# A change to a kernel

A Trainium2 kernel in Tile for eight cores. Each change is traced through the code before it is run; then its result is given, and at the end why.

## The inputs

From the reference program:

~~~python
kernel_name = 'mk_recurrent_d1_jaxref_r8_e1f749'
~~~

The reference program's inputs, by name, type and shape, before any split over the cores:

~~~text
L0_attn_hidden_states: bfloat16 [4, 256, 512]
L0_attn_in_proj_w: bfloat16 [18560, 512]
L0_attn_conv_w: bfloat16 [10240, 1, 4]
L0_attn_conv_b: bfloat16 [10240]
L0_attn_dt_bias: bfloat16 [128]
L0_attn_D: bfloat16 [128]
L0_attn_norm_w: bfloat16 [8192]
L0_attn_out_proj_w: bfloat16 [512, 8192]
L0_ffn_gate_w: bfloat16 [16, 512]
L0_ffn_u: bfloat16 [896, 512]
L0_ffn_g: bfloat16 [896, 512]
L0_ffn_d: bfloat16 [512, 896]
~~~

## The kernel

This version passes the check below.

~~~python
import numpy as np
import concourse.bass as bass
import concourse.tile as tile
from concourse import mybir
BF = mybir.dt.bfloat16
F16 = mybir.dt.float16
F32 = mybir.dt.float32
ACT = mybir.ActivationFunctionType
ALU = mybir.AluOpType
AX = mybir.AxisListType
ENG = mybir.EngineType
PSUM = bass.MemoryType.PSUM
EPS = 1e-5
GROUPS = [list(range(8))]
def input_shard_spec():
    c8 = ("core_a", "core_b", "hbm")
    return {
        "L0_attn_dt_bias": (c8,),
        "L0_attn_D": (c8,),
        "L0_attn_norm_w": (c8,),
        "L0_attn_out_proj_w": (None, c8),
        "L0_ffn_u": (c8, None),
        "L0_ffn_g": (c8, None),
        "L0_ffn_d": (None, c8),
    }
def kernel(tc, ins, outs):
    nc = tc.nc
    out = outs[0]
    X = ins["L0_attn_hidden_states"][:, :, :].rearrange("b s h -> (b s) h")
    W = ins["L0_attn_in_proj_w"]
    CW = ins["L0_attn_conv_w"][:, :, :].rearrange("c o k -> c (o k)")
    CB_ = ins["L0_attn_conv_b"]
    V, S, G, T = nc.vector, nc.scalar, nc.gpsimd, nc.tensor
    import ml_dtypes
    bf = ml_dtypes.bfloat16
    p = np.arange(128)
    NPK = 224 + 32 + 112 + 16 + 40 + 32
    pack = np.zeros((8, 128, NPK), bf)
    for c in range(8):
        pack[c, :, 0:224] = ((np.arange(224)[None, :] - 96) > (p % 32)[:, None]).astype(bf)
        ni = np.zeros((128, 32), np.float32)
        ni[p, p % 32] = -float(2 ** 24)
        pack[c, :, 224:256] = ni.astype(bf)
        for e in range(2):
            pack[c, 2 * c + e, 256 + e * 56:256 + (e + 1) * 56] = 1.0
        d64 = np.zeros((128, 16), np.float16)
        d64[p, p % 16] = 64.0
        pack[c, :, 368:384] = d64.view(bf)
        f = np.zeros((128, 20), np.float32)
        f[:, 0] = -(16 * c + (p % 16) + 1) / 64.0
        f[:, 1] = -(((p // 16) % 2).astype(np.float32))
        f[:, 2:18] = 16 - np.arange(16)
        pack[c, :, 384:424] = f.view(bf)
        pack[c, :, 424:456] = (ni != 0).astype(bf)
    pack_d = nc.inline_tensor(pack.reshape(8 * 128, NPK), name="packc")
    ident_d = nc.inline_tensor(np.eye(128).astype(bf), name="identc")
    from contextlib import ExitStack
    es = ExitStack()
    with es:
        cp = es.enter_context(tc.sbuf_pool(name="const", bufs=1))
        wa = es.enter_context(tc.sbuf_pool(name="worka", bufs=2))
        def sb(shape, dt, name):
            return cp.tile(shape, dt, name=name)
        wk = es.enter_context(tc.sbuf_pool(name="late", bufs=2))
        ees = ExitStack()
        ep = ees.enter_context(tc.sbuf_pool(name="early", bufs=1))
        mm = es.enter_context(tc.tile_pool(name="mm", bufs=2, space=PSUM))
        cy = es.enter_context(tc.tile_pool(name="cy", bufs=2, space=PSUM))
        sgp = es.enter_context(tc.tile_pool(name="sg", bufs=1, space=PSUM))
        rot = [0]
        def etile(shape, dt, name):
            r = rot[0] % 4
            rot[0] += 1
            return sgp.tile(shape, dt, name=name, tag="seg%d" % r)
        man = ExitStack()
        man.enter_context(tc.manual_schedule(engines={ENG.Activation, ENG.PE, ENG.SP, ENG.DVE}))
        def eb(shape, dt, name):
            return ep.tile(shape, dt, name=name)
        wke = ees.enter_context(tc.sbuf_pool(name="earlyw", bufs=2))
        S.preload_act_table_set("natural_log_exp_and_others")
        xt = eb([128, 8, 512], BF, "xt")
        xv = X.rearrange("(t p) h -> p t h", p=128)
        ident = sb([128, 128], BF, "ident")
        nc.sync.dma_start(out=xt[:, 0:2, :], in_=xv[:, 0:2, :])
        S.dma_start(out=ident[:], in_=ident_d[:, :])
        pid = nc.partition_id()
        dn = eb([128, 4, 112], BF, "dn")
        pk = sb([128, NPK], BF, "pk")
        cw = sb([128, 10, 4], BF, "cw")
        rows = eb([18, 128], BF, "rows")
        dtb = sb([128, 1], BF, "dtb")
        Db = sb([128, 16], BF, "Db")
        xo = sb([128, 8, 64], BF, "xo")
        g1 = bass.ds(pid, 1)
        dtT = eb([128, 4, 16], BF, "dtT")
        WT = sb([128, 4, 19 * 128], BF, "WT")
        xrT = eb([128, 4, 1024], BF, "xrT")
        uT = sb([128, 4, 112], BF, "uT")
        gT = sb([128, 4, 112], BF, "gT")
        gwT = sb([128, 4, 16], BF, "gwT")
        WoT = sb([128, 8, 512], BF, "WoT")
        def wload(i, n, r0, gs, r1=0):
            src = W[bass.ds(pid * gs + (r0 + r1), n), :]
            nc.sync.dma_start_transpose(out=WT[:, :, 128 * i:128 * i + n], in_=src)
        nc.sync.dma_start_transpose(out=dtT[:], in_=W[bass.ds(pid * 16 + 18432, 16), :])
        S.dma_start(out=xt[:, 2:4, :], in_=xv[:, 2:4, :])
        S.dma_start(out=xt[:, 4:8, :], in_=xv[:, 4:8, :])
        wload(0, 128, 16384, 128)
        wload(1, 128, 17408, 128)
        wload(2, 256, 8192, 1024)
        wload(4, 256, 8192, 1024, 256)
        wload(6, 512, 8192, 1024, 512)
        wload(10, 512, 0, 1024)
        wload(14, 512, 0, 1024, 512)
        with tc.manual_schedule(engines={ENG.Pool}):
            G.dma_start(out=pk[:], in_=pack_d[bass.ds(pid * 128, 128), :])
            G.dma_start(out=dtb[:], in_=ins["L0_attn_dt_bias"][:].unsqueeze(0).to_broadcast([8, 16]).unsqueeze(2))
            G.dma_start(out=cw[:, 0:2, :], in_=CW[8192:10240, :].rearrange("(t g p) k -> g p t k", t=2, g=8)[g1])
            G.dma_start(out=cw[:, 2:10, :], in_=CW[0:8192, :].rearrange("(g t p) k -> g p t k", g=8, t=8)[g1])
            G.dma_start(out=rows[0:2, :], in_=CB_[8192:10240].rearrange("(t g p) -> g t p", t=2, g=8)[g1])
            G.dma_start(out=rows[2:10, :], in_=CB_[0:8192].rearrange("(g t p) -> g t p", g=8, t=8)[g1])
            G.dma_start(out=rows[10:18, :], in_=ins["L0_attn_norm_w"][:].rearrange("(t p) -> t p", p=128))
            G.dma_start(out=dn[:], in_=ins["L0_ffn_d"][:, :].rearrange("(t p) k -> p t k", p=128))
            G.dma_start(out=Db[:], in_=ins["L0_attn_D"][:].unsqueeze(0).to_broadcast([128, 16]))
        zst = pk[:, 0:224]
        nit = pk[:, 224:256]
        es_t = pk[0:16, 256:368]
        d64t = pk[:, 368:384].bitcast(F16)
        av = pk[:, 384:424].bitcast(F32)
        rank_t = av[:, 2:18]
        eye32 = pk[:, 424:456]
        ones_c = sb([128, 128], BF, "ones_c")
        V.memset(ones_c[:], 1.0)
        mhalf = sb([128, 1], F32, "mhalf")
        V.memset(mhalf[:], -0.5)
        DI = sb([128, 16, 128], BF, "DI")
        wst = sb([128, 4, 10, 32], BF, "wst")
        Ks = sb([128, 4, 2590], BF, "Ks")
        dpool = es.enter_context(tc.tile_pool(name="bounce", bufs=2, space=bass.MemoryType.DRAM))
        xc = sb([128, 8, 256], BF, "xc")
        G.affine_select(out=DI[:], in_=Db[:].unsqueeze(2).to_broadcast([128, 16, 128]),
                        pattern=[[0, 16], [1, 128]], compare_op=ALU.is_equal, fill=0.0, base=0, channel_multiplier=-1)
        G.dma_start(out=xo[:], in_=xv[:, :, bass.ds(pid * 64, 64)])
        Pps = [sb([128, 10, 259], BF, "Pp%d" % z) for z in range(2)]
        for z in range(2):
            V.memset(Pps[z][:, :, 0:3], 0.0)
        xnT = sb([128, 4, 1024], BF, "xnT")
        st6 = sb([128, 8, 6], F32, "st6")
        mv = sb([128, 8, 2], F32, "mv")
        lnr = sb([128, 8], F32, "lnr")
        lnb = sb([128, 8], F32, "lnb")
        def cpy(eng, o, i):
            if eng == "v":
                V.tensor_copy(o, i)
            elif eng == "g":
                G.tensor_copy(o, i)
            else:
                S.copy(o, i)
        def ln_stats(t0, t1):
            for t in range(t0, t1):
                V.bn_stats(out=st6[:, t, :], in_=xt[:, t, :])
            for t in range(t0, t1):
                V.bn_aggr(out=mv[:, t, :], in_=st6[:, t, :])
        def ln_rs(t0, t1):
            n = t1 - t0
            ve = wke.tile([128, 8], F32, name="ve", tag="ve", bufs=3)
            V.tensor_scalar(ve[:, 0:n], mv[:, t0:t1, 1], EPS, None, ALU.add)
            S.activation(ve[:, 0:n], ve[:, 0:n], ACT.Ln)
            S.activation(lnr[:, t0:t1], ve[:, 0:n], ACT.Exp, scale=-0.5)
        def ln_b(t0, t1):
            V.scalar_tensor_tensor(lnb[:, t0:t1], mv[:, t0:t1, 0], -1.0, lnr[:, t0:t1], ALU.mult, ALU.mult)
        his = {}
        def ln_hi(t):
            hi = wke.tile([128, 2, 512], BF, name="hi", tag="hi", bufs=4)
            for j in range(2):
                V.tensor_scalar(hi[:, j, :], xt[:, t + j, :], lnr[:, t + j:t + j + 1], lnb[:, t + j:t + j + 1], ALU.mult, ALU.add)
            his[t] = hi
        def ln_t(t, eng):
            ttrans(his[t][:], xnT, t, eng)
        def ttrans(src, dst, t, eng):
            ps = etile([128, 4, 256], BF, "tp")
            for k in range(4):
                for j in range(2):
                    T.transpose(ps[:, k, 128 * j:128 * j + 128], src[:, j, 128 * k:128 * k + 128], ident[:])
            cpy(eng, dst[:, :, 128 * t:128 * t + 256], ps[:])
        sgs, xtok, bct = {}, {}, {}
        def inproj(b, i0, ps):
            for c in range(2):
                for k in range(4):
                    T.matmul(ps[:, c, :], lhsT=WT[:, k, 128 * (i0 + c):128 * (i0 + c) + 128],
                             rhs=xnT[:, k, 256 * b:256 * b + 256],
                             start=(c == 0 and k == 0), stop=(c == 1 and k == 3), skip_group_check=True)
        def a_in(b, i0, eng="v"):
            ps = mm.tile([128, 2, 256], F32, name="ip", tag="mm")
            inproj(b, i0, ps)
            cpy(eng, Pps[b % 2][:, i0:i0 + 2, 3:259], ps[:])
        bns = {}
        def a_ksw(b, i0, i1):
            n = 259 * (i1 - i0)
            dr = dpool.tile([128, n], BF, name="bn%d" % i0, tag="bn%d" % i0)
            sv = Pps[b % 2][:].rearrange("p i t -> p (i t)")
            nc.sync.dma_start(out=dr[:], in_=sv[:, 259 * i0:259 * i1])
            bns[b, i0] = dr
        def a_ks(b, i0, i1):
            a_ksw(b, i0, i1)
            a_ksr(b, i0, i1)
        def a_ksr(b, i0, i1):
            n = 259 * (i1 - i0)
            dr = bns[b, i0]
            rv = dr[:].rearrange("(g c) n -> c g n", g=4)
            for k in range(4):
                nc.sync.dma_start(out=Ks[32 * k:32 * k + 32, :, 259 * i0:259 * i1 - 3], in_=rv[:, :, k:n - 3 + k])
        def a_conv(b, i0):
            ps = etile([128, 2, 256], F32, "cv")
            for c in range(2):
                for g in range(4):
                    T.matmul(ps[32 * g:32 * g + 32, c, :], lhsT=wst[:, g, i0 + c, :], rhs=Ks[:, g, 259 * (i0 + c):259 * (i0 + c) + 256],
                             start=(c == 0), stop=(c == 1), skip_group_check=True)
            if i0 == 0:
                bct[b] = wa.tile([128, 2, 256], BF, name="bct", tag="bct")
            for c in range(2):
                o = bct[b][:, c, :] if i0 == 0 else xc[:, i0 - 2 + c, :]
                S.activation(o, ps[:, c, :], ACT.Silu, bias=cbf[:, i0 + c:i0 + c + 1])
        def a_xt(b, ch, eng):
            ps = etile([128, 8, 128], BF, "xtp") if b >= 2 else cy.tile([128, 8, 128], BF, name="xtp", tag="cy")
            for i in range(8):
                T.transpose(ps[:, i, :], xc[:, i, 128 * ch:128 * ch + 128], ident[:])
            xtok[b, ch] = wa.tile([128, 1024], BF, name="xtok", tag="xtok%d" % ch)
            cpy(eng, xtok[b, ch][:], ps[:].rearrange("p i c -> p (i c)"))
        def conv_w():
            ps = cy.tile([128, 4, 10], F32, name="cws", tag="cy")
            for k in range(4):
                for g in range(4):
                    T.matmul(ps[32 * k:32 * k + 32, g, :], lhsT=ident[:, 32 * g:32 * g + 32], rhs=cw[:, :, k],
                             start=(g == 0), stop=(g == 3), skip_group_check=True)
            cws = eb([128, 4, 10], BF, "cws")
            V.tensor_copy(cws[:], ps[:])
            G.tensor_tensor(wst[:], cws[:].unsqueeze(3).to_broadcast([128, 4, 10, 32]),
                            eye32.unsqueeze(1).unsqueeze(1).to_broadcast([128, 4, 10, 32]), ALU.mult)
            ps = cy.tile([128, 18], BF, name="rwt", tag="cy")
            T.transpose(ps[:], rows[:], ident[0:18, 0:18])
            V.tensor_copy(cbf[:], ps[:])
        def a_gate(b, i0):
            if i0 == 0:
                sgs[b] = wa.tile([128, 8, 256], BF, name="sgt", tag="sgt")
            ps = mm.tile([128, 2, 256], F32, name="ig", tag="mm")
            inproj(b, 10 + i0, ps)
            S.activation(sgs[b][:, i0:i0 + 2, :], ps[:], ACT.Silu)
        dtr = eb([128, 1024], F32, "dtr")
        dtbf = sb([128, 1], F32, "dtbf")
        csS = sb([128, 1024], F16, "csS")
        vS = sb([128, 1024], F16, "vS")
        def dt_mm(c0, c1):
            ps = mm.tile([128, 512], F32, name="dtp", tag="mm")
            for k in range(4):
                T.matmul(ps[:, 0:c1 - c0], lhsT=WT[:, k, 18 * 128:19 * 128], rhs=xnT[:, k, c0:c1], start=(k == 0), stop=(k == 3))
            S.activation(dtr[:, c0:c1], ps[:, 0:c1 - c0], ACT.Identity, bias=dtbf[:, 0:1])
        t1 = eb([128, 1024], F32, "t1")
        dtc = eb([128, 1024], F32, "dtc")
        hi16 = eb([128, 1024], F16, "hi16")
        def dt_chain_a(c0, c1):
            s = slice(c0, c1)
            S.activation(t1[:, s], dtr[:, s], ACT.Abs)
            S.activation(t1[:, s], t1[:, s], ACT.Exp, scale=-1.0)
            S.activation(t1[:, s], t1[:, s], ACT.Ln, bias=1.0)
        def dt_chain_m(c0, c1):
            s = slice(c0, c1)
            V.scalar_tensor_tensor(dtc[:, s], dtr[:, s], 0.0, t1[:, s], ALU.max, ALU.add)
            V.tensor_scalar(dtc[:, s], dtc[:, s], 0.001, 100.0, ALU.max, ALU.min)
        def dt_chain_m2(c0, c1):
            s = slice(c0, c1)
            S.activation(t1[:, s], dtc[:, s], ACT.Ln)
            V.tensor_scalar(dtr[:, s], dtc[:, s], av[:, 0:1], None, ALU.mult)
        def dt_chain_b(c0, c1, E):
            cs = dtc
            s = slice(c0, c1)
            for z in range(c0, c1, 128):
                V.tensor_tensor_scan(cs[:, z:z + 128], ones_c[:], dtr[:, z:z + 128], 0.0, ALU.mult, ALU.add)
            if E is V:
                V.tensor_copy(hi16[:, s], cs[:, s])
                V.scalar_tensor_tensor(csS[:, s], hi16[:, s], av[:, 1:2], cs[:, s], ALU.mult, ALU.add)
                V.scalar_tensor_tensor(dtr[:, s], t1[:, s], 1.0 / 64.0, cs[:, s], ALU.mult, ALU.subtract)
                V.tensor_copy(hi16[:, s], dtr[:, s])
                V.scalar_tensor_tensor(vS[:, s], hi16[:, s], av[:, 1:2], dtr[:, s], ALU.mult, ALU.add)
            else:
                G.tensor_scalar(t1[:, s], t1[:, s], 1.0 / 64.0, None, ALU.mult)
                G.tensor_scalar(hi16[:, s], cs[:, s], av[:, 1:2], None, ALU.mult)
                G.tensor_tensor(csS[:, s], hi16[:, s], cs[:, s], ALU.add)
                G.tensor_tensor(dtr[:, s], t1[:, s], cs[:, s], ALU.subtract)
                G.tensor_scalar(hi16[:, s], dtr[:, s], av[:, 1:2], None, ALU.mult)
                G.tensor_tensor(vS[:, s], hi16[:, s], dtr[:, s], ALU.add)
        dT = sb([112, 512], BF, "dT")
        def ffn_w():
            ps = etile([112, 4, 128], BF, "td")
            for k in range(4):
                T.transpose(ps[:, k, :], dn[:, k, :], ident[:])
            V.tensor_copy(dT[:].rearrange("p (k f) -> p k f", k=4), ps[:])
        st = {}
        bc = lambda a: a[:].unsqueeze(2).to_broadcast([128, 8, 16])
        rk = rank_t.unsqueeze(1).to_broadcast([128, 8, 16])
        lgs = eb([128, 8, 16], F32, "lgs")
        gsum = eb([128, 16], F32, "gsum")
        wrT = sb([16, 8, 128], BF, "wrT")
        wr = sb([128, 8, 16], BF, "wr")
        def argtop(lt, nm):
            m = sb([128, 8], F32, "m" + nm)
            V.tensor_reduce(m[:], lt[:], AX.X, ALU.max)
            oh = eb([128, 8, 16], F32, "oh" + nm)
            V.tensor_tensor(oh[:], lt[:], bc(m), ALU.is_equal)
            V.tensor_tensor(oh[:], oh[:], rk, ALU.mult)
            k = sb([128, 8], F32, "k" + nm)
            V.tensor_reduce(k[:], oh[:], AX.X, ALU.max)
            V.tensor_tensor(oh[:], oh[:], bc(k), ALU.is_equal)
            return m, oh
        def router_a():
            lg = cy.tile([128, 9, 16], F32, name="lg", tag="cy")
            for k in range(4):
                T.matmul(lg[:, 8, :], lhsT=ones_c[:], rhs=gwT[:, k, :], start=(k == 0), stop=False, skip_group_check=True)
            for t in range(8):
                for k in range(4):
                    T.matmul(lg[:, t, :], lhsT=xrT[:, k, 128 * t:128 * t + 128], rhs=gwT[:, k, :],
                             start=False, stop=(t == 7 and k == 3), skip_group_check=True)
            V.tensor_copy(gsum[:], lg[:, 8, :])
            V.tensor_tensor(lgs[:], mv[:, :, 0].unsqueeze(2).to_broadcast([128, 8, 16]), gsum[:].unsqueeze(1).to_broadcast([128, 8, 16]), ALU.mult)
            V.tensor_tensor(lgs[:], lg[:, 0:8, :], lgs[:], ALU.subtract)
        def router_b():
            V.tensor_tensor(lgs[:], lgs[:], bc(lnr), ALU.mult)
            m1, oh1 = argtop(lgs, "1")
            st["rt"] = m1, oh1
        def router_b1():
            m1, oh1 = st["rt"]
            lg2 = eb([128, 8, 16], F32, "lg2")
            V.scalar_tensor_tensor(lg2[:], oh1[:], -1e30, lgs[:], ALU.mult, ALU.add)
            m2, oh2 = argtop(lg2, "2")
            e2 = sb([128, 8], F32, "e2")
            V.tensor_tensor(e2[:], m1[:], m2[:], ALU.subtract)
            st["rt"] = e2, oh1, oh2
        def router_b2():
            e2, oh1, oh2 = st["rt"]
            S.activation(e2[:], e2[:], ACT.Tanh, scale=0.5)
            w1 = sb([128, 8], F32, "w1")
            V.tensor_scalar(w1[:], e2[:], 0.5, 0.5, ALU.mult, ALU.add)
            V.tensor_scalar(e2[:], e2[:], -0.5, 0.5, ALU.mult, ALU.add)
            V.tensor_tensor(oh1[:], oh1[:], bc(w1), ALU.mult)
            V.tensor_tensor(oh2[:], oh2[:], bc(e2), ALU.mult)
            V.tensor_tensor(wr[:], oh1[:], oh2[:], ALU.add)
        def router_c():
            ps = etile([16, 8, 128], BF, "twr")
            for t in range(8):
                T.transpose(ps[:, t, :], wr[:, t, :], ident[:])
            V.tensor_copy(wrT[:], ps[:])
        cbf = sb([128, 18], F32, "cbf")
        nwf = cbf[:, 10:18]
        def wout():
            G.tensor_tensor(WoT[:], WoT[:], nwf.unsqueeze(2).to_broadcast([128, 8, 512]), ALU.mult)
        fT = sb([112, 1024], BF, "fT")
        def ffn_h1(hf):
            sl = slice(512 * hf, 512 * hf + 512)
            ps = etile([112, 512], F32, "fg")
            for k in range(4):
                T.matmul(ps[:], lhsT=gT[:, k, :], rhs=xnT[:, k, sl], start=(k == 0), stop=(k == 3))
            S.activation(fT[:, sl], ps[:], ACT.Silu)
            ps2 = etile([112, 512], F32, "fu")
            for k in range(4):
                T.matmul(ps2[:], lhsT=uT[:, k, :], rhs=xnT[:, k, sl], start=(k == 0), stop=(k == 3))
            V.tensor_tensor(fT[:, sl], ps2[:], fT[:, sl], ALU.mult)
        def ffn_h2(hf):
            sl = slice(512 * hf, 512 * hf + 512)
            ps3 = etile([112, 512], F32, "fw")
            T.matmul(ps3[:], lhsT=es_t, rhs=wrT[:].rearrange("p a b -> p (a b)")[:, sl], start=True, stop=True)
            V.tensor_tensor(fT[:, sl], ps3[:], fT[:, sl], ALU.mult)
        def ffn_d(t, eng):
            ps = mm.tile([128, 512], F32, name="fd", tag="mm")
            T.matmul(ps[:], lhsT=fT[:, 128 * t:128 * t + 128], rhs=dT[:], start=True, stop=True)
            cpy(eng, fsend[:, :, t, :], ps[:].rearrange("p (s f) -> p s f", s=8))
        def ffn_x():
            with tc.collective(replica_groups=GROUPS, shared_outs=[frecv[:]], sems=1) as cc:
                (recv,) = cc.sems
                inc = cc.remote_dma_broadcast_einops(
                    frecv[:].rearrange("p r t f -> p r (t f)"), fsend[:].rearrange("p r t f -> p r (t f)"),
                    remote_sem=recv, rearrange="R P S F -> S P R F")
                cc.wait_inc(recv, inc, acquire=[frecv[:]])
        def ffn_sum():
            f4 = xp.tile([128, 4, 8, 64], F32, name="f4", tag="fsx")
            G.tensor_tensor(f4[:], frecv[:, 0:4], frecv[:, 4:8], ALU.add)
            G.tensor_tensor(f4[:, 0:2], f4[:, 0:2], f4[:, 2:4], ALU.add)
            G.tensor_tensor(f4[:, 0], f4[:, 0], f4[:, 1], ALU.add)
            st["fs"] = f4
        def ffn_silu():
            S.activation(gg[:], st["fs"][:, 0], ACT.Silu)
        def s_cb(b):
            bc_t = bct[b]
            cbp = cy.tile([128, 2, 128], F32, name="cbp", tag="cy")
            for ch in range(2):
                T.matmul(cbp[:, ch, :], lhsT=bc_t[:, 0, 128 * ch:128 * ch + 128], rhs=bc_t[:, 1, 128 * ch:128 * ch + 128],
                         start=(ch == 0), stop=(ch == 1), skip_group_check=True)
            cbs = wk.tile([128, 2, 128], BF, name="cbs", tag="cbs")
            V.tensor_copy(cbs[:], cbp[:])
            st["cb", b] = cbs
            btp = cy.tile([128, 128], BF, name="btp", tag="cy")
            T.transpose(btp[:], bc_t[:, 0, 0:128], ident[:])
            bt = wk.tile([128, 128], BF, name="bt", tag="bt")
            V.tensor_copy(bt[:], btp[:])
            st["bt", b] = bt
        def s_seg(b, ch, with_v):
            tk = 256 * b + 128 * ch
            if b >= 2:
                nm = ("L%d" if with_v else "Ch%d") % b
                dst = st["pre", nm, ch] if ("pre", nm, ch) in st else xp.tile([128, 16, 128], BF, name=nm, tag="%s_%d" % (nm, ch))
            else:
                dst = wk.tile([128, 16, 128], BF, name="L" if with_v else "Ch", tag="L" if with_v else "Ch", bufs=2 if with_v else 1)
            st["L" if with_v else "Ch", b, ch] = dst
            banks = [sgp.tile([128, 4, 128], F32, name="seg%d" % r, tag="seg%d" % r) for r in range(4)]
            if with_v:
                for r in range(4):
                    T.matmul(banks[r][:], lhsT=vS[32 * r:32 * r + 32, tk:tk + 128],
                             rhs=d64t[32 * r:32 * r + 32, 4 * r:4 * r + 4].unsqueeze(2).to_broadcast([32, 4, 128]),
                             start=True, stop=False, skip_group_check=True)
                for q in range(4):
                    for r in range(4):
                        T.matmul(banks[r][:, :, 32 * q:32 * q + 32], lhsT=zst[32 * r:32 * r + 32, 96 - 32 * q:224 - 32 * q],
                                 rhs=nit[32 * r:32 * r + 32, :].unsqueeze(1).to_broadcast([32, 4, 32]),
                                 start=False, stop=False, skip_group_check=True)
            for hh in range(4):
                for r in range(4):
                    T.matmul(banks[r][:, hh, :],
                             lhsT=d64t[32 * r:32 * r + 32, 4 * r + hh:4 * r + hh + 1].to_broadcast([32, 128]),
                             rhs=csS[32 * r:32 * r + 32, tk:tk + 128],
                             start=(hh == 0 and not with_v), stop=(hh == 3), skip_group_check=True)
            for r in range(4):
                S.activation(dst[:, 4 * r:4 * r + 4, :], banks[r][:], ACT.Exp)
            if with_v and ch == 0 and b != 1:
                st["lw", b] = wk.tile([128, 16], BF, name="lw", tag="lw", bufs=4)
                V.tensor_copy(st["lw", b][:], dst[:, :, 127])
        def s_xs(b):
            if b == 1:
                st["lw", b] = wk.tile([128, 16], BF, name="lw", tag="lw", bufs=4)
                V.tensor_copy(st["lw", b][:], st["L", b, 0][:, :, 127])
            xs = wk.tile([128, 16, 64], BF, name="xs", tag="xs", bufs=1)
            V.tensor_tensor(xs[:], xtok[b, 0][:].rearrange("p (h q) -> p h q", h=16),
                            st["lw", b][:].unsqueeze(2).to_broadcast([128, 16, 64]), ALU.mult)
            st["xs", b] = xs
        def s_state(b):
            prev = wk.tile([128, 1024], BF, name="prev", tag="prev", bufs=1)
            st["prev", b] = prev
            for q in range(2):
                ps = cy.tile([128, 512], F32, name="stp", tag="cy")
                T.matmul(ps[:], lhsT=st["bt", b][:], rhs=st["xs", b][:, 8 * q:8 * q + 8, :].rearrange("p h q -> p (h q)"), start=True, stop=True)
                cpy("s" if b == 1 or (b == 3 and q == 1) else "v", prev[:, 512 * q:512 * q + 512], ps[:])
        def s_lcb(b, ch):
            L = st["L", b, ch]
            V.tensor_tensor(L[:], L[:], st["cb", b][:, ch, :].unsqueeze(1).to_broadcast([128, 16, 128]), ALU.mult)
        def s_di(b, ch, E):
            L = st["L", b, ch]
            E.tensor_tensor(L[:], L[:], DI[:], ALU.add)
        def s_ch(b):
            Ch = st["Ch", b, 1]
            V.tensor_tensor(Ch[:], Ch[:], bct[b][:, 1, 128:256].unsqueeze(1).to_broadcast([128, 16, 128]), ALU.mult)
        def s_y(b, ch, q):
            if q == 0:
                st["yg", b, ch] = wk.tile([128, 8, 128], BF, name="yg", tag="yg%d" % ch)
            yg, xk, L = st["yg", b, ch], xtok[b, ch], st["L", b, ch]
            ps = cy.tile([128, 4, 128], F32, name="yp", tag="cy")
            for i in range(4):
                n = 2 if ch == 0 else 3
                for m in range(1, n):
                    for hb in range(2):
                        h = 8 * q + 2 * i + hb
                        o = ps[64 * hb:64 * hb + 64, i, :]
                        lt = xk[:, 64 * h:64 * h + 64]
                        kw = dict(start=(i == 0 and m == 1), stop=(i == 3 and m == n - 1), skip_group_check=True)
                        if m == 1:
                            T.matmul(o, lhsT=lt, rhs=L[:, h, :], **kw)
                        else:
                            T.matmul(o, lhsT=st["prev", b][:, 64 * h:64 * h + 64], rhs=st["Ch", b, 1][:, h, :], **kw)
            V.tensor_tensor(yg[:, 4 * q:4 * q + 4, :], ps[:], sgs[b][:, 4 * q:4 * q + 4, 128 * ch:128 * ch + 128], ALU.mult)
        def s_sq(b, ch):
            yg = st["yg", b, ch]
            if ch == 0:
                st["rs", b] = wk.tile([128, 2], F32, name="rs", tag="rs")
            sq = wk.tile([128, 8, 128], BF, name="sq", tag="xs" if (b, ch) == (3, 1) else "sq", bufs=1)
            V.tensor_tensor(sq[:], yg[:], yg[:], ALU.mult)
            st["sq", b, ch] = sq
        def s_ss(b, ch):
            ssp = cy.tile([128, 1], F32, name="ssp", tag="cy")
            for i in range(8):
                T.matmul(ssp[:], lhsT=st["sq", b, ch][:, i, :], rhs=ones_c[:, 0:1], start=(i == 0), stop=(i == 7))
            rs = st["rs", b][:, ch:ch + 1]
            V.tensor_scalar(rs, ssp[:], 1.0 / 1024.0, EPS, ALU.mult, ALU.add)
            if b < 3:
                G.tensor_tensor(rs, rs, mhalf[:], ALU.pow)
        def s_rstd(b, sl=slice(0, 2)):
            rs = st["rs", b]
            S.activation(rs[:, sl], rs[:, sl], ACT.Ln)
            S.activation(rs[:, sl], rs[:, sl], ACT.Exp, scale=-0.5)
        def s_send3(ch):
            so = xp.tile([128, 8, 64], BF, name="ssend", tag="ssend3_%d" % ch, bufs=1)
            st["ssend", 3, ch] = so
            opv = st["op", ch]
            rs = st["rs", 3][:, ch:ch + 1]
            S.activation(so[:], opv, ACT.Copy, scale=rs)
        def s_o(b, ch, ev=True):
            op = mm.tile([128, 512], F32, name="op", tag="mm")
            yg = st["yg", b, ch]
            for i in range(8):
                T.matmul(op[:], lhsT=yg[:, i, :], rhs=WoT[:, i, :], start=(i == 0), stop=(i == 7))
            opv = op[:].rearrange("p (s f) -> p s f", s=8)
            if not ev:
                st["op", ch] = opv
                return
            if ch == 0:
                st["ssend", b] = xp.tile([128, 8, 2, 64], BF, name="ssend", tag="ssend%d" % b, bufs=1)
            if b == 2:
                S.activation(st["ssend", b][:, :, ch, :], opv, ACT.Copy, scale=st["rs", b][:, ch:ch + 1])
            else:
                V.tensor_scalar(st["ssend", b][:, :, ch, :], opv, st["rs", b][:, ch:ch + 1], None, ALU.mult)
        OUT = out[:, :, :].rearrange("b s h -> (b s) h")
        def s_x(b, c0=0, n=2):
            rv_t = xp.tile([128, 8, n, 64], BF, name="srecv", tag="srecv%d_%d" % (b, c0), bufs=1)
            with tc.collective(replica_groups=GROUPS, shared_outs=[rv_t[:]], sems=1) as cc:
                (recv,) = cc.sems
                src = st["ssend", b, c0][:] if n == 1 else st["ssend", b][:].rearrange("p r t f -> p r (t f)")
                inc = cc.remote_dma_broadcast_einops(
                    rv_t[:].rearrange("p r t f -> p r (t f)"), src,
                    remote_sem=recv, rearrange="R P S F -> S P R F")
                cc.wait_inc(recv, inc, acquire=[rv_t[:]])
            st["rv", b, c0] = rv_t
        def fin_sum(b, rv_t, og):
            sm = wk.tile([128, 2, 64], F32, name="sm", tag="sm")
            s4 = wk.tile([128, 4, 2, 64], F32, name="s4", tag="s4", bufs=1)
            G.tensor_tensor(s4[:], rv_t[:, 0:4], rv_t[:, 4:8], ALU.add)
            G.tensor_tensor(s4[:, 0:2], s4[:, 0:2], s4[:, 2:4], ALU.add)
            G.tensor_tensor(sm[:], s4[:, 0], s4[:, 1], ALU.add)
            G.tensor_tensor(sm[:], sm[:], gg[:, 2 * b:2 * b + 2, :], ALU.mult)
            G.tensor_tensor(og[:], sm[:], xo[:, 2 * b:2 * b + 2, :], ALU.add)
        def fin(b, c0=0, n=2):
            rv_t = st["rv", b, c0]
            t0 = 2 * b + c0
            og = xp.tile([128, n, 64], BF, name="og", tag="og%d_%d" % (b, c0), bufs=1)
            fin_sum(b, rv_t, og)
            gr = xp.tile([128, 8, n, 64], BF, name="gr", tag="gr%d_%d" % (b, c0), bufs=1)
            with tc.collective(replica_groups=GROUPS, shared_outs=[gr[:]], sems=1) as cc:
                (recv,) = cc.sems
                inc = cc.remote_dma_broadcast_einops(
                    gr[:].rearrange("p r t f -> p r (t f)"), og[:].rearrange("p t f -> p (t f)"),
                    remote_sem=recv, repeat="R P F -> S P R F")
                cc.wait_inc(recv, inc, acquire=[gr[:]])
            st["gr", b, c0] = gr
        def fin_store(b, c0=0, n=2):
            gr = st["gr", b, c0]
            if n == 1:
                r0 = 256 * b + 128 * c0
                nc.sync.dma_start(out=OUT[r0:r0 + 128, :], in_=gr[:].rearrange("p r t f -> p (r t f)"))
                return
            ov = OUT[256 * b:256 * b + 256, :].rearrange("(j p) (r f) -> p r j f", p=128, r=8)
            for j in range(2):
                nc.sync.dma_start(out=ov[:, :, j, :], in_=gr[:, :, j, :])
        ln_stats(0, 2)
        ln_rs(0, 2)
        ln_stats(2, 3)
        ln_b(0, 2)
        ln_hi(0)
        ln_stats(3, 4)
        ln_rs(2, 4)
        ln_t(0, "s")
        V.tensor_copy(WT[:, :, 18 * 128:19 * 128].rearrange("p k (r h) -> p k r h", r=8), dtT[:].unsqueeze(2).to_broadcast([128, 4, 8, 16]))
        G.tensor_copy(dtbf[:], dtb[:])
        dt_mm(0, 256)
        ln_b(2, 4)
        ln_hi(2)
        ln_t(2, "s")
        ln_stats(4, 8)
        dt_chain_a(0, 256)
        ln_rs(4, 8)
        a_in(0, 0)
        dt_chain_m(0, 256)
        dt_chain_m2(0, 256)
        ln_b(4, 8)
        ln_hi(4)
        a_in(0, 2, "s")
        ln_hi(6)
        a_in(0, 4, "s")
        ln_t(4, "s")
        a_ksw(0, 0, 6)
        dt_chain_b(0, 256, V)
        ln_t(6, "s")
        nc.sync.dma_start_transpose(out=gwT[:], in_=ins["L0_ffn_gate_w"][:, :])
        a_in(0, 6, "s")
        a_in(0, 8, "s")
        a_ksw(0, 6, 10)
        a_ksr(0, 0, 6)
        a_ksr(0, 6, 10)
        nc.sync.dma_start_transpose(out=xrT[:], in_=X)
        nc.sync.dma_start_transpose(out=uT[:], in_=ins["L0_ffn_u"][:, :])
        nc.sync.dma_start_transpose(out=gT[:], in_=ins["L0_ffn_g"][:, :])
        nc.sync.dma_start_transpose(out=WoT[:], in_=ins["L0_attn_out_proj_w"][:, :])
        conv_w()
        s_seg(0, 0, True)
        dt_mm(256, 512)
        dt_mm(512, 1024)
        dt_chain_a(256, 1024)
        a_in(1, 0)
        ffn_w()
        s_seg(0, 1, True)
        dt_chain_m(256, 1024)
        dt_chain_m2(256, 1024)
        a_in(1, 2)
        s_seg(0, 1, False)
        a_in(1, 4)
        a_gate(0, 0)
        dt_chain_b(256, 512, G)
        dt_chain_b(512, 1024, G)
        a_conv(0, 0)
        a_gate(0, 2)
        a_conv(0, 2)
        s_ch(0)
        s_cb(0)
        a_in(1, 6)
        a_conv(0, 4)
        a_gate(0, 4)
        a_in(1, 8)
        a_ks(1, 0, 6)
        s_lcb(0, 0)
        s_di(0, 0, G)
        a_gate(0, 6)
        a_conv(0, 6)
        a_in(2, 0)
        a_conv(0, 8)
        a_ks(1, 6, 10)
        s_lcb(0, 1)
        s_di(0, 1, G)
        wout()
        router_a()
        a_gate(1, 0)
        a_xt(0, 0, "v")
        s_xs(0)
        a_xt(0, 1, "s")
        ffn_h1(0)
        s_state(0)
        a_in(2, 2)
        s_y(0, 0, 0)
        ffn_h1(1)
        router_b()
        s_y(0, 0, 1)
        a_gate(1, 2)
        a_conv(1, 0)
        s_sq(0, 0)
        s_y(0, 1, 0)
        router_b1()
        a_gate(1, 4)
        a_conv(1, 2)
        a_conv(1, 4)
        s_y(0, 1, 1)
        s_ss(0, 0)
        s_sq(0, 1)
        router_b2()
        a_in(2, 4)
        a_ksw(2, 0, 6)
        a_conv(1, 6)
        a_gate(1, 6)
        a_conv(1, 8)
        router_c()
        S.preload_act_table_set("natural_log_exp_and_others")
        a_in(2, 6)
        ffn_h2(0)
        ffn_h2(1)
        a_in(2, 8)
        s_ss(0, 1)
        s_seg(1, 0, True)
        a_xt(1, 0, "v")
        s_cb(1)
        a_ksw(2, 6, 10)
        a_ksr(2, 0, 6)
        a_ksr(2, 6, 10)
        a_in(3, 0)
        def h1a():
            s_seg(1, 1, True)
            s_o(0, 0)
            a_in(3, 2)
            s_xs(1)
            s_lcb(1, 0)
            s_di(1, 0, G)
            a_xt(1, 1, "v")
            s_seg(1, 1, False)
            s_lcb(1, 1)
            s_di(1, 1, G)
            s_o(0, 1)
            s_x(0)
            s_state(1)
            s_ch(1)
            s_seg(2, 0, True)
            s_y(1, 0, 0)
            ffn_d(0, "v")
            ffn_d(1, "v")
            s_seg(2, 1, True)
            s_y(1, 0, 1)
            ffn_d(2, "v")
            a_in(3, 4)
            a_ksw(3, 0, 6)
            s_seg(2, 1, False)
            ffn_d(3, "v")
            s_sq(1, 0)
            s_y(1, 1, 0)
            ffn_d(4, "v")
            a_in(3, 6)
            s_seg(3, 0, True)
            s_ss(1, 0)
            ffn_d(5, "v")
            s_y(1, 1, 1)
            a_in(3, 8)
            a_ksw(3, 6, 10)
            s_sq(1, 1)
            ffn_d(6, "v")
            s_seg(3, 1, True)
            ffn_d(7, "v")
            ffn_x()
            s_o(1, 0)
            s_ss(1, 1)
            s_seg(3, 1, False)
        def h2x():
            s_o(1, 1)
            s_x(1)
            a_conv(2, 0)
            a_conv(2, 2)
            a_conv(2, 4)
            a_ksr(3, 0, 6)
            a_gate(2, 0)
            s_ch(2)
            s_cb(2)
            a_gate(2, 2)
            a_conv(2, 6)
            s_lcb(2, 0)
            s_di(2, 0, G)
            ffn_sum()
            a_gate(2, 4)
            a_conv(2, 8)
            a_ksr(3, 6, 10)
            s_lcb(2, 1)
            a_xt(2, 0, "v")
            a_gate(2, 6)
            a_xt(2, 1, "s")
            s_xs(2)
            s_di(2, 1, V)
            a_conv(3, 0)
            s_y(2, 0, 0)
            a_gate(3, 0)
            s_state(2)
            a_conv(3, 2)
            s_y(2, 0, 1)
            a_conv(3, 4)
            s_sq(2, 0)
            s_cb(3)
            a_gate(3, 2)
            s_y(2, 1, 0)
            s_ch(3)
            a_conv(3, 6)
            ffn_silu()
            s_ss(2, 0)
            s_lcb(3, 0)
            a_conv(3, 8)
            s_y(2, 1, 1)
            a_gate(3, 4)
            s_sq(2, 1)
            fin(0)
            fin_store(0)
            fin(1)
            fin_store(1)
            a_xt(3, 0, "s")
        def fb():
            rv2 = xp.tile([128, 8, 2, 64], BF, name="srecv", tag="srecv2", bufs=1)
            gr2 = [xp.tile([128, 512], BF, name="gr", tag="gr2_%d" % c, bufs=1) for c in range(2)]
            og2 = xp.tile([128, 2, 64], BF, name="og", tag="og2", bufs=1)
            rv3 = [xp.tile([128, 8, 64], BF, name="srecv", tag="srecv3_%d" % c, bufs=1) for c in range(2)]
            gr3 = [xp.tile([128, 512], BF, name="gr", tag="gr3_%d" % c, bufs=1) for c in range(2)]
            og3 = [xp.tile([128, 64], BF, name="og", tag="og3_%d" % c, bufs=1) for c in range(2)]
            s_xs(3)
            s_o(2, 0)
            s_ss(2, 1)
            s_lcb(3, 1)
            a_xt(3, 1, "s")
            s_state(3)
            s_o(2, 1)
            s_di(3, 0, V)
            s_di(3, 1, V)
            a_gate(3, 6)
            S.preload_act_table_set("natural_log_exp_and_others")
            s_y(3, 0, 0)
            with tc.collective(replica_groups=GROUPS, shared_outs=[rv2[:], gr2[0][:], gr2[1][:], rv3[0][:], rv3[1][:], gr3[0][:], gr3[1][:]], sems=6) as cc:
                q = cc.sems
                def send_x(dst, src, sem):
                    return cc.remote_dma_broadcast_einops(dst, src, remote_sem=sem, rearrange="R P S F -> S P R F")
                def send_g(dst, src, sem):
                    return cc.remote_dma_broadcast_einops(dst, src, remote_sem=sem, repeat="R P F -> S P R F")
                def tail_sum(c):
                    sm = wk.tile([128, 64], F32, name="sm3", tag="sm3")
                    s4 = wk.tile([128, 4, 64], F32, name="s43", tag="s4", bufs=1)
                    V.tensor_tensor(s4[:], rv3[c][:, 0:4, :], rv3[c][:, 4:8, :], ALU.add)
                    V.tensor_tensor(s4[:, 0:2], s4[:, 0:2], s4[:, 2:4], ALU.add)
                    V.tensor_tensor(sm[:], s4[:, 0], s4[:, 1], ALU.add)
                    V.tensor_tensor(sm[:], sm[:], gg[:, 6 + c, :], ALU.mult)
                    V.tensor_tensor(og3[c][:], sm[:], xo[:, 6 + c, :], ALU.add)
                n = send_x(rv2[:].rearrange("p r t f -> p r (t f)"), st["ssend", 2][:].rearrange("p r t f -> p r (t f)"), q[0])
                cc.wait_inc(q[0], n, acquire=[rv2[:]])
                s_y(3, 0, 1)
                s_y(3, 1, 0)
                s_y(3, 1, 1)
                s_sq(3, 0)
                s_sq(3, 1)
                s_o(3, 0, False)
                s_ss(3, 0)
                s_rstd(3, slice(0, 1))
                s_ss(3, 1)
                s_send3(0)
                s_rstd(3, slice(1, 2))
                fin_sum(2, rv2, og2)
                n = 0
                for t in range(2):
                    n += send_g(gr2[t][:].rearrange("p (r f) -> p r f", r=8), og2[:, t, :], q[1])
                cc.wait_inc(q[1], n, acquire=[gr2[0][:], gr2[1][:]])
                n = send_x(rv3[0][:], st["ssend", 3, 0][:], q[2])
                cc.wait_inc(q[2], n, acquire=[rv3[0][:]])
                s_o(3, 1, False)
                s_send3(1)
                tail_sum(0)
                n = send_x(rv3[1][:], st["ssend", 3, 1][:], q[3])
                n0 = send_g(gr3[0][:].rearrange("p (r f) -> p r f", r=8), og3[0][:], q[4])
                cc.wait_inc(q[3], n, acquire=[rv3[1][:]])
                tail_sum(1)
                n1 = send_g(gr3[1][:].rearrange("p (r f) -> p r f", r=8), og3[1][:], q[5])
                cc.wait_inc(q[4], n0, acquire=[gr3[0][:]])
                cc.wait_inc(q[5], n1, acquire=[gr3[1][:]])
            for j in range(2):
                nc.sync.dma_start(out=OUT[512 + 128 * j:640 + 128 * j, :], in_=gr2[j][:])
            nc.sync.dma_start(out=OUT[768:896, :], in_=gr3[0][:])
            S.dma_start(out=OUT[896:1024, :], in_=gr3[1][:])
        man.close()
        man.enter_context(tc.manual_schedule(engines={ENG.Activation, ENG.PE, ENG.SP}))
        ees.close()
        xp = es.enter_context(tc.sbuf_pool(name="xch", bufs=1, reuse_waits="tile"))
        fsend = xp.tile([128, 8, 8, 64], BF, name="fsend", tag="fsx")
        frecv = xp.tile([128, 8, 8, 64], BF, name="frecv")
        gg = xp.tile([128, 8, 64], F32, name="gg")
        for nm, ch in (("L3", 0), ("L3", 1), ("Ch3", 1), ("Ch2", 1)):
            st["pre", nm, ch] = xp.tile([128, 16, 128], BF, name=nm, tag="%s_%d" % (nm, ch))
        h1a()
        man.close()
        man.enter_context(tc.manual_schedule(engines={ENG.Activation, ENG.PE, ENG.SP, ENG.DVE}))
        h2x()
        man.close()
        with tc.manual_schedule(engines={ENG.Activation, ENG.PE, ENG.SP, ENG.DVE, ENG.Pool}):
            fb()
~~~

## The check

Each version is built for the chip and then run in the instruction-level simulator with its race detector on. The run must end, and the outputs must be finite and agree with the reference within bounds. A version can fail by a data race, a semaphore race, a deadlock, NaN or inf, wrong values, a read of memory that it has not written, or a refusal by the build. The simulator fills memory that was never written with NaN and refuses most reads of bytes that still belong to an earlier tile. Tile gives a tile its slot at its first write; tiles of one tag take their slots in the order in which the code first writes them, while other ready work may be reordered; a deadlock over slots is found when the kernel is built. The race detector takes semaphore waits and drains, with what follows from them, as order. Queue order serves between TensorE's matmuls and transposes, except in the row-tile case below; on another engine it does not order a compute instruction's write after an earlier compute instruction's read, whatever the distance. It also counts as data races, when nothing orders them, two engines on one PSUM bank and 32-partition quadrant, reads included; two matmuls from different row tiles of one tiling mode into one bank and quadrant; and two Pool instructions in which different Q7 cores both read or both write the same 16 partitions, the cores being counted from each operand's start partition. A wait on an engine's compute instruction covers its earlier compute instructions. Most reads of SBUF or PSUM bytes last written under another tensor's name are refused, padding included.

## Change 1, to the kernel above

~~~diff
--- before.py
+++ after.py
@@ -446,7 +446,7 @@
             for q in range(2):
                 ps = cy.tile([128, 512], F32, name="stp", tag="cy")
                 T.matmul(ps[:], lhsT=st["bt", b][:], rhs=st["xs", b][:, 8 * q:8 * q + 8, :].rearrange("p h q -> p (h q)"), start=True, stop=True)
-                cpy("s" if b == 1 or (b == 3 and q == 1) else "v", prev[:, 512 * q:512 * q + 512], ps[:])
+                cpy("s" if b == 3 and q == 1 else "v", prev[:, 512 * q:512 * q + 512], ps[:])
         def s_lcb(b, ch):
             L = st["L", b, ch]
             V.tensor_tensor(L[:], L[:], st["cb", b][:, ch, :].unsqueeze(1).to_broadcast([128, 16, 128]), ALU.mult)
@@ -676,54 +676,54 @@
         def h1a():
             s_seg(1, 1, True)
             s_o(0, 0)
-            a_in(3, 2)
             s_xs(1)
             s_lcb(1, 0)
             s_di(1, 0, G)
+            s_seg(1, 1, False)
+            a_in(3, 2)
             a_xt(1, 1, "v")
-            s_seg(1, 1, False)
+            s_seg(2, 0, True)
             s_lcb(1, 1)
             s_di(1, 1, G)
             s_o(0, 1)
             s_x(0)
+            s_seg(2, 1, True)
             s_state(1)
             s_ch(1)
-            s_seg(2, 0, True)
             s_y(1, 0, 0)
             ffn_d(0, "v")
-            ffn_d(1, "v")
-            s_seg(2, 1, True)
-            s_y(1, 0, 1)
-            ffn_d(2, "v")
             a_in(3, 4)
             a_ksw(3, 0, 6)
             s_seg(2, 1, False)
-            ffn_d(3, "v")
+            s_y(1, 0, 1)
+            ffn_d(1, "v")
+            a_in(3, 6)
             s_sq(1, 0)
             s_y(1, 1, 0)
-            ffn_d(4, "v")
-            a_in(3, 6)
             s_seg(3, 0, True)
-            s_ss(1, 0)
-            ffn_d(5, "v")
-            s_y(1, 1, 1)
+            ffn_d(2, "v")
             a_in(3, 8)
             a_ksw(3, 6, 10)
+            s_y(1, 1, 1)
+            s_ss(1, 0)
+            s_seg(3, 1, True)
+            s_o(1, 0)
             s_sq(1, 1)
+            s_seg(3, 1, False)
+            ffn_d(3, "v")
+            s_ss(1, 1)
+            s_o(1, 1)
+            a_conv(2, 0)
+            ffn_d(4, "v")
+            a_conv(2, 2)
+            ffn_d(5, "v")
+            a_conv(2, 4)
             ffn_d(6, "v")
-            s_seg(3, 1, True)
             ffn_d(7, "v")
+            a_ksr(3, 0, 6)
             ffn_x()
-            s_o(1, 0)
-            s_ss(1, 1)
-            s_seg(3, 1, False)
+            s_x(1)
         def h2x():
-            s_o(1, 1)
-            s_x(1)
-            a_conv(2, 0)
-            a_conv(2, 2)
-            a_conv(2, 4)
-            a_ksr(3, 0, 6)
             a_gate(2, 0)
             s_ch(2)
             s_cb(2)
~~~

### Trace

1. Hunk 1: `cpy` in `s_state` sends both `prev` halves for b=1 to VectorE instead of ScalarE (`stp`, tag `cy`, 2 bufs). Hunk 2 reorders `h1a` (tags `mm`, `cy`, `seg0..3`, `L`, `Ch`, `lw`, `sq`). It also moves `s_o(1,1)`, `s_x(1)`, `a_conv(2,0..4)` and `a_ksr(3,0,6)` from the head of `h2x` into `h1a`, where DVE and Pool are scheduled automatically. No shape changes and no call is dropped.

2. Hunk 1. `cpy` becomes `V.tensor_copy(prev[:, 512q:512q+512], ps[:])`: fp32 PSUM to bf16 SBUF, legal on VectorE, same values. `stp` for q=0 and q=1 takes both `cy` slots; the next `cy` user, `s_y(1,0,0)`, waits for the first copy. Each copy depends on its matmul and, `prev` having one slot, on the reads of the b=0 `prev` in `s_y(0,1,0)` and `s_y(0,1,1)`, which stand before `h1a`, so this closes.

3. Are the four `s_seg` calls safe so early? The sequence is now (1,1,T), (1,1,F), (2,0,T), (2,1,T), (2,1,F), (3,0,T), (3,1,T), (3,1,F), the same relative sequence as before. Each reuses banks `seg0..3` after the four `ACT.Exp` reads. Bank r receives only row tile r within a call, so no two row tiles meet in a bank. `Ch` for b=1 has one slot, whose predecessor Ch(0) was last read by `s_y(0,1,1)`, before `h1a`. L2, L3, Ch2 and Ch3 are separate `xp` tiles, whose reuse of early space waits per tile.

4. `lw` has 4 bufs: lw0, then lw1 in `s_xs(1)`, lw2 in `s_seg(2,0,True)`, lw3 in `s_seg(3,0,True)`; four slots for four tiles. `s_xs(1)` still reads `L[1,0]` at column 127 before `s_lcb(1,0)` multiplies it. Closed.

5. Does every producer still precede its consumer for batch 1? `s_lcb(1,1)`, `s_di(1,1)`, `s_state(1)` and `s_ch(1)` precede `s_y(1,1,0)`. `s_y(1,0,1)` precedes `s_sq(1,0)`; `s_y(1,1,1)` precedes `s_ss(1,0)` and `s_sq(1,1)`. `sq` has one slot: `s_ss(1,0)` on PE reads it before `s_sq(1,1)` is written in code. `rs[:,0]` is produced by `s_ss(1,0)` before `s_o(1,0)`, and `rs[:,1]` by `s_ss(1,1)` before `s_o(1,1)`; previously `s_o(1,0)` also followed its `s_ss`.

6. Can the `mm` slots lock? Late order: `a_in(3,8)`, `s_o(1,0)`, `ffn_d(3)`, `s_o(1,1)`, `ffn_d(4)`. `s_o(1,0)` is freed by a V multiply needing the Pool `pow` of `rs`, which needs `ssp`, whose PE matmuls precede it. `s_o(1,1)` likewise needs `s_ss(1,1)`, placed earlier on PE; `sq(1,1)` needs V work on finished `yg` and the one `sq` slot, whose last reader `s_ss(1,0)` stands earlier on PE. No wait points forward on PE, so no cycle.

7. `Pps[1]`: `a_in(3,2)` and `a_in(3,4)` precede `a_ksw(3,0,6)`; `a_in(3,6)` and `a_in(3,8)` precede `a_ksw(3,6,10)`. Tiles 0..5 and 6..9 are complete in both cases.

8. `a_conv(2,0..4)`: `bct[2]` takes the slot of `bct[0]`, finished with in `s_cb(0)` and `s_ch(0)`. It writes `xc` columns that `a_xt(1,0)` and `a_xt(1,1)` read; both stand earlier, so the overwrite waits. The `etile` counter advances in the same call order, after `s_seg(3,1,False)` as before. Silu needs another table set after the last Exp; the Trainium skill states that the compiler back end places a load before each activation that needs one.

9. Does `a_ksr(3,0,6)` overwrite live `Ks`? It writes columns 0..1550 (259*6-3=1551). `a_conv(2,4)`, its last reader, ends at 259*5+256=1551 and stands before it. `a_conv(2,6)`, still in `h2x`, starts at 1554. Closed by disjoint ranges and order.

10. Collectives: order remains `s_x(0)`, `ffn_x`, `s_x(1)`, `fin(0)`, the same on all cores. All eight `ffn_d` precede `ffn_x`, so `fsend` is full; `ssend1` is filled by `s_o(1,0)` and `s_o(1,1)` before `s_x(1)`. Could `ffn_x` wait on something held behind it? `a_ksr(3,0,6)` ahead on SP needs only local PE work. The internals of the collective are not printed.

11. Weighing: no fault was met. The riskiest new access is the `Ks` overwrite by `a_ksr(3,0,6)`, closed by `a_conv(2,4)` standing before it and the slice ending `259 * i1 - 3`. A small doubt remains over collectives under automatic DVE and Pool scheduling. The forecast is a pass.

Verdict before the run: it passes the check (chance of passing: 83 in 100).

### Result

The version passed the check.

## Why change 1 passed

A near version read memory that it had not written, or went out of bounds:

~~~text
concourse.bass_interp.WorkerFailure: Worker process crashed during simulation: 2 (exit code 1), 7 (exit code 1), 8 (exit code 1)
Worker 2 raised RuntimeError: Attempt to read data for sbuf tensor rs_1505 (id: 108) accessed memory that's uninitialized
(The other workers' errors are in this exception's `raised`, and on stderr.)
~~~

From that version to this one:

~~~diff
--- before.py
+++ after.py
@@ -712,6 +712,6 @@
             s_seg(3, 1, False)
             ffn_d(3, "v")
+            s_ss(1, 1)
             s_o(1, 1)
-            s_ss(1, 1)
             a_conv(2, 0)
             ffn_d(4, "v")
~~~

The reordered `h1a` could most easily have broken at the two per-token scales of batch 1. `s_o(1, 1)` is not b == 2, so it evicts with `V.tensor_scalar(st["ssend", b][:, :, ch, :], opv, st["rs", b][:, ch:ch + 1], None, ALU.mult)`, reading column 1 of `rs`. That column is first written in `s_ss(1, 1)` by `V.tensor_scalar(rs, ssp[:], 1.0 / 1024.0, EPS, ALU.mult, ALU.add)`, then raised by the Pool `pow`. A dependency exists only on a write that the code has already issued.

In this version `s_ss(1, 1)` stands before `s_o(1, 1)`, and `s_ss(1, 0)` before `s_o(1, 0)`. In the near version the pair was swapped, so the multiply had no earlier writer of column 1 to wait for. The message names `rs_1505` as uninitialized; it does not name the reading instruction, but the swap is all that differs, and that multiply is the only read of column 1 that the swap puts ahead of its write. The rule comes from the check: a version can fail by a read of memory that it has not written. The passing kernel before the change was protected by `s_ss(1,1)` in `h1a` and `s_o(1, 1)` at the head of `h2x`.

On a chip. No chip run of this version is shown, and a pass in the simulator leaves that open.

The trace in hindsight. The forecast was right. Step 5 decided it: "`rs[:,1]` by `s_ss(1,1)` before `s_o(1,1)`" is the order that the near version lacks.

Step 5 is false in "previously `s_o(1,0)` also followed its `s_ss`" only if read as `s_ss(1, 1)`; its own `s_ss(1, 0)` did come first, so it stands. Recounted: 259*6-3 = 1551, 259*5+256 = 1551 and 259*6 = 1554 hold, as do four `lw` tiles in four slots.

Step 3 speaks of four `s_seg` calls where `h1a` has eight, as its own list shows. Step 11 called the `Ks` overwrite the riskiest new access; it is not new, since the old `h2x` also ran `a_ksr(3, 0, 6)` after `a_conv(2, 4)`, and the near version's failure shows `rs` to be the weaker place. Step 10 is too narrow in "needs only local PE work": `a_ksr(3, 0, 6)` also reads the DRAM tile that `a_ksw(3, 0, 6)` writes from VectorE copies, but that work is local too, so its conclusion stands. Step 10 left collective internals open; the pass settles that doubt for the simulator, and `cc.wait_inc` itself by default holds no engine, while later uses of the acquired buffers wait.

To carry over. When calls that fill and use a small per-column tile are reordered in Tile code, check for each column that the writing call still stands before the reading call, since Tile orders a read only after writes already issued.
